# A change to a kernel

A Trainium2 kernel in raw Bass. Each change is traced through the code before it is run; then its result is given, and at the end why.

## The inputs

The reference program's inputs, by name, type and shape:

~~~text
x: float32 [8, 256, 128, 128]
L0_conv_offset_w: float32 [8, 256, 3, 3]
L0_conv_offset_b: float32 [8]
L0_conv_mod_w: float32 [4, 256, 3, 3]
L0_conv_mod_b: float32 [4]
L0_conv_kv_w: float32 [512, 256, 1, 1]
L0_conv_kv_b: float32 [512]
L0_conv_out_w: float32 [256, 256, 1, 1]
L0_conv_out_b: float32 [256]
L1_conv_weight: float32 [256, 1]
L1_conv_bias: float32 [256, 1]
~~~

## The kernel

This version passes the check below. Parts that the changes do not touch are left out, as marked.

~~~python
from contextlib import ExitStack
import concourse.bass as bass
from concourse import mybir
ALU = mybir.AluOpType
ACT = mybir.ActivationFunctionType
AX_X = mybir.AxisListType.X
F32 = mybir.dt.float32
U32 = mybir.dt.uint32
P = 128
C, H, W = 256, 128, 128
PIX = H * W
CC = C // P
G = 4
CG = C // G
NTAP = 9
NO = 3 * G
NT = NTAP * NO
NA = C + NT
ROWS = 4
BP = ROWS * W
BLOCKS = H // ROWS
PAIRS = BLOCKS // 2
NJ = ROWS * G
PATCH = 4 * CG
ENT = 2 * CG
VROWS = H
VROW = G * W * ENT
IMG = VROWS * VROW
QR = 2 * ROWS
NQ = H // QR
NH = NJ // 2
RING = 4
SHORT = 2
SAMP_FREE = 4
GRAM_FULL = 3
# ... lines 36 to 43 stand in the diff
MAGIC = 12582912.0
def newton_factors():
    low, factors = (EPS_Z / (4 * GZ)) ** 0.5, []
    while low < 1 - 1e-9:
        f = min(2.6, 3 / (1 + low + low * low)) ** 0.5
        factors.append(f)
        low = min(f * r * (3 - (f * r) ** 2) / 2 for r in (low, 1.0))
    return factors
FACTORS = newton_factors()
def deform_zca_kernel(nc, B, x, wA, biasA, bias_off, wO, bias_o, w_z, bias_z, out):
    v2 = [nc.dram_tensor(f"v2_{j}", [IMG], F32, kind="Internal").ap() for j in range(2)]
    x1 = nc.dram_tensor("x1", [B, CC, P, PIX], F32, kind="Internal").ap()
    x_v = x.rearrange("b (c p) h w -> b p c (h w)", p=P)
    out_v = out.rearrange("b (c p) h w -> b p c (h w)", p=P)
    x1_v = x1.rearrange("b c p n -> b p c n")
    v2_flat = [v.rearrange("(a n) -> a n", a=1) for v in v2]
    v2_rows = [v.rearrange("(r x e) -> x r e", x=W, e=ENT) for v in v2]
    ctx = ExitStack()
    with ctx:
        def sb(name, shape, dt=F32):
            return ctx.enter_context(nc.sbuf_tensor(name, shape, dt))
        def ps(name):
            return ctx.enter_context(nc.psum_tensor(name, [P, 512], F32))
        def sem(name):
            return ctx.enter_context(nc.semaphore(name))
        ident = sb("ident", [P, P])
        shift = sb("shift", [P, 3, P])
        avg8 = sb("avg8", [P, P])
# ... lines 72 to 88 left out
        weight = sb("weight", [P, H * G * 4])
        xa_mem = [sb(f"xa_mem{m}", [P, CC, 2, BP]) for m in range(2)]
        vring = [sb(f"vring{m}", [P, QR + 1, G, 2, CG]) for m in range(2)]
        index_now = [sb(f"index_now{n}", [P, NJ], U32) for n in range(RING)]
        patch = [sb(f"patch{n}", [P, NJ, PATCH]) for n in range(RING)]
        samp_mem = sb("samp_mem", [P, 2, ROWS, C])
        sampT = sb("sampT", [P, CC, BP])
        xr_mem = [sb(f"xr_mem{m}", [P, CC, 2, BP]) for m in range(2)]
        x1T = sb("x1T", [P, ROWS, CC, P + 1])
        gram = sb("gram", [P, B, CC, P + 1])
        xs_mem = sb("xs_mem", [P, CC, 2, BP])
        bst = sb("bst", [P, CC, BLOCKS, 6])
# ... lines 101 to 108 left out
        xa = [[mem[:, :, j, :] for j in range(2)] for mem in xa_mem]
        xs = [xs_mem[:, :, j, :] for j in range(2)]
        xr = [[mem[:, :, j, :] for j in range(2)] for mem in xr_mem]
# ... lines 112 to 122 left out
        st_ld = sem("st_ld")
        st_used = sem("st_used")
        st0_used = sem("st0_used")
# ... lines 126 to 128 left out
        row_full = [[sem(f"row_full{j}{r}") for r in range(ROWS)] for j in range(2)]
# ... lines 130 to 168 left out
        piece_ld = [sem(f"piece_ld{j}") for j in range(NY)]
        y_mm = sem("y_mm")
        y_add = sem("y_add")
        y_st = [sem(f"y_st{j}") for j in range(NY)]
# ... lines 173 to 178 left out
        def area(base, at, n):
            return base[:, at:at + n]
        def alone(eng):
            eng.sem_inc(passed, 1)
# ... lines 183 to 191 left out
        def pairs(eng, pair, unrolled=False):
# ... lines 193 to 203 left out
        def ends(i):
            return isinstance(i, int) and i == 0, isinstance(i, int) and i == PAIRS - 1
        def ago(k, p, g, i, m, q, j):
            jk = (j - k) % 2
            d = (k - j + jk) // 2
            mk = (m + d) % 2
            if g is None or d == 0:
                return None if g is None else (g, i, m, q, jk)
            if isinstance(i, int) and i < d:
                return None if p is None else (p, PAIRS + i - d, mk, (PAIRS + i - d) // 2, jk)
            dq = (d - m + mk) // 2
            return g, i - d, mk, q - dq if dq else q, jk
        def stays(b, i):
            return isinstance(b, int) and isinstance(i, int) and b == 0 and i < HELD
        def xa_turn(b, q):
            return (b * (PAIRS // 2) + q - HELD // 2) * 16 + 16
        def samples_turn(b, i, j):
            if isinstance(b, int) and isinstance(i, int) and b == i == j == 0:
                return 0
            return (b * PAIRS + i) * 4 + 2 * j - 1
        def x1_turn(b, i, j):
            end = isinstance(b, int) and isinstance(i, int) and (b, i, j) == (B - 1, PAIRS - 1, 1)
            return (b * PAIRS + i) * 4 + 2 * j + (1 if end else 2)
        def conv_of(a, s, i, m, q):
            return (s, 0, 0, 0) if ends(i)[1] else (a, i + 1, 1 - m, q + m)
        held_two = [p_n[:, :, :].rearrange("p j e -> p (j e)").rearrange("p (c n) -> p c n", c=CC)
                    for p_n in patch]
        held = [two[:, :, k * (2 * BP):(k + 1) * (2 * BP)] for two in held_two for k in range(2)]
# ... lines 232 to 237 stand in the diff
        weight_now = psI[:, 512 - 2 * NJ * 4:512]
        total = psI[:, 0:NH // 2 * CG].rearrange("p (t e) -> p t e", e=CG)
        block = ctx.enter_context(nc.Block())
        gm = area(small, 0, CC * B).rearrange("p (c b) -> p c b", b=B)
        rs = area(small, 16, CC * B).rearrange("p (c b) -> p c b", b=B)
        sums = area(small, 32, CC * B).rearrange("p (c b) -> p c b", b=B)
        st2 = area(small, 48, CC * B * 2).rearrange("p (c b k) -> p c b k", b=B, k=2)
        g_b = area(small, 80, CC * B).rearrange("p (c b) -> p c b", b=B)
        a_b = area(small, 96, CC * B).rearrange("p (c b) -> p c b", b=B)
        d_b = area(small, 112, CC * B).rearrange("p (c b) -> p c b", b=B)
        mu = area(small, 128, CC)
        gmu = area(small, 136, CC * B).rearrange("p (c b) -> p c b", b=B)
        cst = area(small, 152, CC * B).rearrange("p (c b) -> p c b", b=B)
        tr = area(small, 168, CC)
        rtr = area(small, 172, CC)
        srt = area(small, 176, CC)
        var = area(small, 184, CC * B).rearrange("p (c b) -> p c b", b=B)
        scr = area(taps_all, 0, CC * B * P).rearrange("p (c b n) -> p c b n", b=B, n=P)
        cov = area(biasB, 0, CC * P).rearrange("p (c n) -> p c n", n=P)
        Y = area(x1T_all, 256, CC * P).rearrange("p (c n) -> p c n", n=P)
        Z = area(x1T_all, 512, CC * P).rearrange("p (c n) -> p c n", n=P)
        T = area(x1T_all, 768, CC * P).rearrange("p (c n) -> p c n", n=P)
        rowsT = area(sampT_all, 0, CC * 4 * P).rearrange("p (c k n) -> p c k n", k=4, n=P)
        dg = area(wB_all, 0, CC * P).rearrange("p (c n) -> p c n", n=P)
        pw = area(wB_all, 256, CC * P).rearrange("p (c n) -> p c n", n=P)
# ... lines 263 to 276 stand in the diff
        P_ROWS = P_STATS[B - 1] + 1
        P_GRAM = {0: P_STATS[0] + 1, B - 1: P_ROWS + CC}
        P_CROSS = P_GRAM[B - 1] + CC
        P_TRACE = P_CROSS + CC
        P_PW = P_TRACE + 1
        P_CST = P_PW + CC
        @block.sync
        def _(eng):
            for dst, src in ((wA_sb[:, :, :], wA.rearrange("(c p) n -> p c n", p=P)),
                             (wO_sb[:, :, :], wO.rearrange("(c p) n -> p c n", p=P)),
                             (biasA_sb[:, :], biasA.partition_broadcast(P)),
                             (off_b[:, :], bias_off.partition_broadcast(P)),
                             (bo_sb[:, :], bias_o), (wz_sb[:, :], w_z), (bz_sb[:, :], bias_z)):
                eng.dma_start(dst, src).then_inc(const_ld, 16)
            for n, store in enumerate((*v_st, *x1_st)):
                eng.dma_start(opening[:, n, :], bias_o).then_inc(store, 16)
            def pixels(b, i):
                return x_v[bass.ds(b, 1), :, :, bass.ds(eng.snap(i * (2 * BP)), 2 * BP)]\
# ... lines 295 to 303 stand in the diff
            def load_a(b, i, m):
                if stays(b, i):
                    return
                src = pixels(b, i)
                eng.wait_ge(row_full[1][ROWS - 1], b * PAIRS + i)
                alone(eng)
                eng.dma_start(xa_mem[m][:, :, :, :].rearrange("p c j n -> p c (j n)"), src)\
                   .then_inc(xa_ld[m], 16)
            def load_r(b, i, m, q):
                src = pixels(b, i)
                eng.wait_ge(x1_st[m], (b * (PAIRS // 2) + q) * 16 + 16)
                alone(eng)
                eng.dma_start(xr_mem[m][:, :, :, :].rearrange("p c j n -> p c (j n)"), src)\
                   .then_inc(xr_ld[m], 16)
            def image(p, g, a, s):
                if a is None and g is None:
                    for i in AGAIN:
                        eng.dma_start(passing[i - HELD], x_v[s, :, :, i * (2 * BP):(i + 1) * (2 * BP)])\
                           .then_inc(piece_ld[i], 16)
                    for n in range(RING):
                        eng.dma_start(held_two[n], x_v[s, :, :, n * (4 * BP):(n + 1) * (4 * BP)])\
                           .then_inc(piece_ld[2 * n], 16)
                    for i in range(2 * RING, HELD):
                        if i >= HELD - 2:
                            eng.wait_ge(st0_used, i - (HELD - 2) + 1)
                            alone(eng)
                        eng.dma_start(held[i], x_v[s, :, :, i * (2 * BP):(i + 1) * (2 * BP)])\
                           .then_inc(piece_ld[i], 16)
# ... lines 332 to 345 stand in the diff
                pairs(eng, pair, g is None)
            def first_conv():
                load_a(0, 0, 0)
            run(eng, image, first_conv)
            for j in range(2):
                eng.wait_ge(psG_full[j], B * PAIRS + GRAM_FULL)
# ... lines 352 to 364 stand in the diff
        def _(eng):
            eng.memset(taps[:, 0, 0, :], 0.0).then_inc(setup_v, 1)
            eng.memset(x1T[:, :, :, :], 1.0).then_inc(setup_v, 1)
            eng.memset(gram[:, :, :, :], 0.0).then_inc(setup_v, 1)
            eng.memset(vring[0][:, QR, :, 0, :], 0.0).then_inc(setup_v, 1)
            eng.memset(vring[1][:, QR, :, 0, :], 0.0).then_inc(setup_v, 1)
            eng.wait_ge(consts, 11)
            eng.wait_ge(const_ld, 16 * 7)
            eng.wait_ge(setup_v, 5)
            eng.tensor_tensor(grid[:, :, :], grid[:, :, :],
                              off_b[:, 0:2 * G].unsqueeze(1).to_broadcast([P, H, 2 * G]), ALU.add)\
               .then_inc(setup_v, 1)
            eng.tensor_scalar(first_patch[:, :, :], first_patch[:, :, :], float(W * ENT), None, ALU.mult)\
# ... lines 378 to 389 stand in the diff
                def step(ins):
                    nonlocal count
                    count += 1
                    ins.then_inc(st_v, 1)
                    eng.wait_ge(st_v, b * NS + count)
# ... lines 395 to 402 stand in the diff
                    agg = eng.bn_aggr(mv[:, c, :], bst[:, c, :, :].rearrange("p n s -> p (n s)"))
                step(agg)
                step(eng.tensor_tensor(msq[:, :], mv[:, :, 0], mv[:, :, 0], ALU.mult))
                step(eng.tensor_tensor(mv[:, :, 1], mv[:, :, 1], msq[:, :], ALU.add))
                eng.wait_ge(psI_full, b * 2 + 1)
                pg = psI[:, 0:CC * 2].rearrange("p (c k) -> p c k", k=2)
                step(eng.tensor_copy(mean_x[:, :], pg[:, :, 0]))
                step(eng.tensor_tensor(msq[:, :], mean_x[:, :], mean_x[:, :], ALU.mult))
                eng.tensor_tensor(rstd_x[:, :], pg[:, :, 1], msq[:, :], ALU.subtract)\
                   .then_inc(psI_free, 1)
                eng.wait_ge(psI_free, b * 2 + 2)
                step(eng.tensor_scalar(rstd_x[:, :], rstd_x[:, :], 0.0, EPS_GN, ALU.max, ALU.add))
                eng.wait_ge(st_a, b + 1)
                step(eng.reciprocal(rstd_x[:, :], rstd_x[:, :]))
                assert count == NS
                for c in range(CC):
                    eng.tensor_scalar(wB[:, c, :], wA_sb[:, c, :], rstd_x[:, c:c + 1],
                                      None, ALU.mult).then_inc(w_ready, 1)
                    eng.tensor_copy(mean_bc[:, c, :], mean_x[:, c:c + 1].to_broadcast([P, P]))\
                       .then_inc(w_ready, 1)
                eng.wait_ge(psI_full, b * 2 + 2)
                eng.tensor_tensor(biasB[:, :], biasA_sb[:, :], psI[:, 0:NA], ALU.subtract)\
                   .then_inc(psI_free, 1)
                eng.wait_ge(psI_free, b * 2 + 3)
            def conv_out(b, i, m, q, j, rows, wide, shared=False):
                top = ends(i)[0]
                for r in rows:
                    k, row = r % 2, j * ROWS + r
                    eng.wait_ge(row_full[j][r], b * PAIRS + i + 2)
# ... lines 432 to 435 left out
                    dst = vring[m][:, row + 1, :, 0, :]
# ... lines 437 to 443 left out
                    elif row == 0:
                        eng.tensor_tensor(taps[:, 1 - m, QR + 1, :], bank[:, C:NA], biasB[:, C:NA],
                                          ALU.add)
                    elif row == QR - 1:
                        eng.tensor_tensor(taps[:, 1 - m, 0, :], bank[:, C:NA], biasB[:, C:NA],
                                          ALU.add)
                    ins = eng.tensor_tensor(taps[:, m, row + 1, :], bank[:, C:NA], biasB[:, C:NA],
                                            ALU.add)
                    if not (shared and row == QR - 1):
                        ins.then_inc(psA_free[k], 1)
# ... lines 454 to 464 left out
            def place(b, q, wide):
# ... lines 466 to 474 left out
                eng.tensor_tensor(a, pq[:, :, 0:2 * G], grid[:, bass.ds(q * QR, QR), :], ALU.add)\
# ... lines 476 to 495 left out
                eng.scalar_tensor_tensor(
                    index[:, bass.ds(q * (QR * G), QR * G)].rearrange("p (r g) -> p r g", g=G),
# ... lines 498 to 513 left out
                wv = weight[:, bass.ds(q * (QR * G * 4), QR * G * 4)]\
# ... lines 515 to 522 left out
            def weights_in(i):
                eng.tensor_copy(weight_now, weight[:, bass.ds(i * (2 * NJ * 4), 2 * NJ * 4)])\
                   .then_inc(w_now, 1)
            def sample(b, i, m, q, j, h):
# ... lines 527 to 529 left out
                mine = patch[n][:, h * NH:(h + 1) * NH, :]
                turn = b * PAIRS + i + 1
                half = samp[j][:, 2 * h:2 * h + 2, :].rearrange("p r (g e) -> p (r g) e", g=G)
                for u in range(2):
                    t = u * (NH // 2)
                    part = mine[:, t:t + NH // 2, :].rearrange("p t (k e) -> p t k e", e=CG)
                    at = ((j * 2 + h) * NH + t) * 4
                    w4 = weight_now[:, at:at + NH // 2 * 4].rearrange("p (t k) -> p t k", k=4)
                    for v in range(2):
                        two = part[:, 2 * v:2 * v + 2, 0:3, :]
# ... lines 540 to 544 left out
                    elif h == 1 or j == 1:
# ... lines 546 to 548 left out
                    eng.tensor_tensor(total, part[:, :, 3, :],
# ... lines 550 to 552 left out
                    eng.tensor_tensor(total, part[:, :, 2, :], total, ALU.add).then_inc(added[j][h][u][0], 1)
                    eng.wait_ge(added[j][h][u][0], turn)
                    eng.tensor_tensor(total, part[:, :, 1, :], total, ALU.add).then_inc(added[j][h][u][1], 1)
                    eng.wait_ge(added[j][h][u][1], turn)
                    if h == u == 0 and not (isinstance(b, int) and isinstance(i, int) and b == i == 0):
                        eng.wait_ge(psT_free[CC - 1], samples_turn(b, i - 1, j) + SAMP_FREE + 1)
                    eng.tensor_tensor(half[:, t:t + NH // 2, :], part[:, :, 0, :], total, ALU.add)\
# ... lines 560 to 567 left out
            def gram_add(b, i):
                eng.wait_ge(psG_full[1], b * PAIRS + i + 1 + GRAM_FULL)
                eng.wait_ge(psG_free, b * PAIRS + i + 1)
                gb = gram[:, bass.ds(b, 1), :, :].rearrange("p a c n -> p (a c n)")
                eng.tensor_tensor(gb, gb, psG[:, 0:CC * (P + 1)], ALU.add).then_inc(psG_free, 1)
            done = 0
            def step(ins):
                nonlocal done
                done += 1
                ins.then_inc(wh_v, 1)
                eng.wait_ge(wh_v, done)
            def images_in(lo, hi):
# ... lines 580 to 583 left out
                step(eng.tensor_scalar(st2[:, :, lo:hi, 0], sums[:, :, lo:hi], 1.0 / PIX, None, ALU.mult))
# ... lines 585 to 588 left out
                step(eng.tensor_scalar(st2[:, :, lo:hi, 1], var[:, :, lo:hi], 1.0 / PIX, None, ALU.mult))
# ... lines 590 to 602 left out
                step(eng.scalar_tensor_tensor(d_b[:, :, lo:hi], g_b[:, :, lo:hi], float(PIX),
                                              a_b[:, :, lo:hi], ALU.mult, ALU.add))
                if final:
                    step(eng.tensor_reduce(mu, d_b, AX_X, ALU.add))
                    step(eng.tensor_scalar(mu, mu, -1.0 / (B * PIX), None, ALU.mult))
# ... lines 608 to 613 left out
                if final:
                    for c in range(CC):
# ... lines 616 to 619 left out
                        step(eng.tensor_scalar(T[0:1, c, :], psT[c][0:1, 3 * P:4 * P], -float(B * PIX),
# ... lines 621 to 627 left out
                        if b == 0:
                            step(eng.tensor_scalar(cov[:, c, :], psA[k % 2][:, 0:P], rs[:, c, b:b + 1],
                                                   None, ALU.mult))
                        else:
                            step(eng.scalar_tensor_tensor(cov[:, c, :], psA[k % 2][:, 0:P],
                                                          rs[:, c, b:b + 1], cov[:, c, :],
                                                          ALU.mult, ALU.add))
            def image(p, g, a, s):
                if a is None and g is None:
                    for i in (*AGAIN, *range(HELD)):
                        src = held[i] if i < HELD else passing[i - HELD]
                        if not (i < 2 * RING and i % 2):
                            eng.wait_ge(piece_ld[i], 16)
                        for c in range(CC):
                            for n in range(2):
                                ins = eng.bn_stats(bst[:, c, i * 2 + n, :], src[:, c, n * BP:(n + 1) * BP])
                        ins.then_inc(st0_used, 1)
                    return
                def pair(i, m, q):
                    first, last = ends(i)
                    ca, ci, cm, cq = conv_of(a, s, i, m, q)
                    prepare = last and ca is not None
                    if last and a is not None and s is None:
                        eng.memset(taps[:, m, QR + 1, :], 0.0).then_inc(edge, 1)
                    for j in range(2):
                        if g is not None:
                            sample(g, i, m, q, j, 0)
                        if ca is not None and not (prepare and j == 0):
# ... lines 656 to 662 stand in the diff
                            take_stats(s, i + 1, j)
                        done = ago(4, p, g, i, m, q, j)
                        if j == 1 and done is not None:
                            gram_add(*done[:2])
                        if ca is not None and not (prepare and j == 0):
                            conv_out(ca, ci, cm, cq, j, (2, 3), g is None, a is not None)
                        if a is not None and j == 1:
                            place(a, i, g is None)
                        if a is not None and j == 0 and not prepare:
                            sum_taps(a, i, m, s is not None)
                        two = ago(2, p, g, i, m, q, j)
                        if two is not None:
                            residual(*two)
                        if j == 1:
                            if last and a is not None:
                                weights_in(0)
# ... lines 679 to 684 stand in the diff
                                sum_taps(a, i, m, s is not None)
                    if a is None and s is None and isinstance(i, int) and i == 1:
                        images_in(0, B - 1)
                pairs(eng, pair)
                if a is None and s is None:
                    residual(g, PAIRS - 1, 1, PAIRS // 2 - 1, 0)
                    gram_add(g, PAIRS - 2)
                    residual(g, PAIRS - 1, 1, PAIRS // 2 - 1, 1)
                    gram_add(g, PAIRS - 1)
            def first_conv():
                prep(0)
                for j in range(2):
                    conv_out(0, 0, 0, 0, j, range(ROWS), True)
            run(eng, image, first_conv)
            images_in(B - 1, B)
            for c in range(CC):
                eng.wait_ge(wh_p, P_CROSS + c)
                step(eng.tensor_tensor(cov[:, c, :], cov[:, c, :], psO[c][:, 0:P], ALU.add))
                step(eng.scalar_tensor_tensor(cov[:, c, :], cov[:, c, :], 1.0 / (B * PIX),
                                              same16[:, :], ALU.mult, ALU.mult))
                step(eng.scalar_tensor_tensor(cov[:, c, :], ident[:, :], EPS_Z, cov[:, c, :],
                                              ALU.mult, ALU.add))
                step(eng.tensor_tensor(Y[:, c, :], cov[:, c, :], ident[:, :], ALU.mult))
            step(eng.tensor_reduce(tr, Y, AX_X, ALU.add))
            mark["w_trace"] = done
            eng.wait_ge(wh_p, P_TRACE)
            step(eng.tensor_copy(tr, psI[:, 0:CC]))
            mark["w_root"] = done
# ... lines 713 to 718 left out
            for n, f in enumerate(FACTORS):
# ... lines 720 to 722 left out
                                             ALU.add).then_inc(ns_t, 1)
                for c in range(CC):
                    eng.wait_ge(ns_zt, n * CC + c + 1)
                    eng.tensor_scalar(Y[:, c, :], psT[c][:, 0:P], f, None, ALU.mult)
                    ins = eng.tensor_scalar(Z[:, c, :], psO[c][:, 0:P], f, None, ALU.mult)
                ins.then_inc(ns_new, 1)
            eng.wait_ge(ns_new, len(FACTORS) + 1)
            eng.wait_ge(wh_a, 3)
            step(eng.reciprocal(srt, srt))
            for c in range(CC):
                step(eng.tensor_scalar(dg[:, c, :], ident[:, :], wz_sb[:, c:c + 1], None, ALU.mult))
            mark["w_root_of_cov"] = done
            for c in range(CC):
                eng.wait_ge(wh_p, P_PW + c)
                step(eng.tensor_scalar(pw[:, c, :], psA[c][:, 0:P], srt[:, c:c + 1], None, ALU.mult))
                step(eng.tensor_scalar(gmu[:, c, :], g_b[:, c, :], mu[:, c:c + 1], None, ALU.add))
            mark["w_pw"] = done
            for c in range(CC):
                eng.wait_ge(wh_p, P_CST + CC - 1)
                step(eng.tensor_scalar(cst[:, c, :], psG[:, c * B:(c + 1) * B], -1.0,
                                       bz_sb[:, c:c + 1], ALU.mult, ALU.add))
            with eng.Fori(0, B) as b:
                eng.wait_ge(y_add, b * NY + Y_FREE)
                for c in range(CC):
                    eng.tensor_scalar(amap[:, c, :], pw[:, c, :], rs[:, c, bass.ds(b, 1)], None,
                                      ALU.mult).then_inc(map_v, 1)
                    eng.tensor_copy(cnow[:, c:c + 1], cst[:, c, bass.ds(b, 1)]).then_inc(map_v, 1)
                eng.wait_ge(map_v, (b + 1) * (2 * CC))
# ... lines 751 to 759 stand in the diff
        @block.gpsimd
        def _(eng):
            for free in (st_used, *row_full[0], *row_full[1], *psO_free,
                         *psO_full, psG_free, *psA_free, psI_free, v_dup):
                eng.sem_inc(free, 1)
            for free in (*sampled[0], *sampled[1]):
                eng.sem_inc(free, 2)
            for free in psT_free:
                eng.sem_inc(free, SAMP_FREE)
            eng.sem_inc(y_add, Y_FREE)
            for gram_end in psG_full:
                eng.sem_inc(gram_end, GRAM_FULL)
            eng.memset(ident[:, :], 0.0).then_inc(zeros, 1)
            eng.memset(shift[:, :, :], 0.0).then_inc(zeros, 1)
            eng.memset(avg8[:, :], 1.0 / GN1).then_inc(zeros, 1)
            eng.memset(same16[:, :], 1.0).then_inc(zeros, 1)
            eng.wait_ge(zeros, 4)
            eng.affine_select(out=ident[:, :], in_=ident[:, :], compare_op=ALU.not_equal, fill=1.0,
                              base=0, pattern=[[-1, P]], channel_multiplier=1).then_inc(consts, 1)
            for d in range(3):
                eng.affine_select(out=shift[:, d, :], in_=shift[:, d, :], compare_op=ALU.not_equal,
                                  fill=1.0, base=1 - d, pattern=[[-1, P]],
                                  channel_multiplier=1).then_inc(consts, 1)
            done = 4
            for m, g in ((avg8, GN1), (same16, GZ)):
                eng.affine_select(out=m[:, :], in_=m[:, :], compare_op=ALU.is_ge, fill=0.0, base=0,
                                  pattern=[[-g, P // g], [0, g]],
                                  channel_multiplier=1).then_inc(consts, 1)
# ... lines 788 to 799 left out
            def gather(b, k, i, m, j):
# ... lines 801 to 803 left out
                alone(eng)
                for t in range(NJ):
                    if t == NH:
                        eng.wait_ge(psG_full[j], b * PAIRS + i + GRAM_FULL - 2)
                        alone(eng)
                    eng.indirect_dma_start(
                        out=patch[n][:, t, :], out_offset=None, in_=v2_flat[k],
                        in_offset=bass.IndirectOffsetOnAxis(ap=index_now[n][:, t:t + 1], axis=1),
                    ).then_inc(got[n][t // NH], 16)
            with eng.Fori(0, B // 2) as h:
                for k in range(2):
# ... lines 815 to 817 left out
                    alone(eng)
# ... lines 819 to 875 left out
        def _(eng):
            eng.wait_ge(consts, 11)
            eng.wait_ge(const_ld, 16 * 7)
            def prep(b):
# ... lines 880 to 885 left out
                for c in range(CC):
                    mm = eng.matmul(psI[:, 0:NA], mean_bc[:, c, :], wB[:, c, :],
                                    start=(c == 0), stop=(c == CC - 1))
                mm.then_inc(psI_full, 1)
            def conv_rows(b, i, m, q, j, rows, wide):
                if j == 0 and 0 in rows and not stays(b, i):
                    eng.wait_ge(xa_ld[m], xa_turn(b, q))
                for r in rows:
                    k = r % 2
                    free = (b * PAIRS + i) * 4 + 2 * j + r // 2 + (0 if wide else 1)
                    if not (isinstance(free, int) and free == 0):
                        eng.wait_ge(psA_free[k], free)
                    for c in range(CC):
                        row = held[i][:, c, (j * ROWS + r) * W:(j * ROWS + r + 1) * W] if stays(b, i) \
                            else xa[m][j][:, c, r * W:(r + 1) * W]
                        mm = eng.matmul(conv_bank[wide][r][:, 0:NA], row,
                                        wB[:, c, :], start=(c == 0), stop=(c == CC - 1))
                    mm.then_inc(row_full[j][r], 1)
            def offsets(b, q, more, wide):
# ... lines 905 to 907 left out
                for dx in range(3):
                    mm = eng.matmul(off_now[wide], shift[:, dx, :], tsum[:, :, dx * NO:(dx + 1) * NO],
                                    start=(dx == 0), stop=(dx == 2))
                mm.then_inc(off_full, 1)
            def turn_samples(b, i, m, q, j):
                for h in range(2):
                    eng.wait_ge(sampled[j][h], b * PAIRS + i + 3)
                for c in range(CC):
                    eng.wait_ge(psT_free[c], samples_turn(b, i, j) + SAMP_FREE)
                    for r in range(ROWS):
                        mm = eng.transpose(psT[c][:, r * W:(r + 1) * W],
                                           samp[j][:, r, c * P:(c + 1) * P], ident[:, :])
                    mm.then_inc(psT_full[c], 1)
            def out_conv(b, i, m, q, j):
                for h in range(CC):
                    eng.wait_ge(psT_free[h], samples_turn(b, i, j) + SAMP_FREE + 1)
                for o in range(CC):
                    eng.wait_ge(psO_free[o], (b * PAIRS + i) * 2 + j + 1)
                    for h in range(CC):
                        mm = eng.matmul(psO[o][:, :], wO_sb[:, h, o * P:(o + 1) * P],
                                        sampT[:, h, :], start=(h == 0), stop=(h == CC - 1))
                    mm.then_inc(psO_full[o], 1)
            def turn_x1(b, i, m, q, j):
                for o in range(CC):
                    eng.wait_ge(psO_free[o], (b * PAIRS + i) * 2 + j + 2)
                for h in range(2):
                    eng.wait_ge(psT_free[h], x1_turn(b, i, j) + SAMP_FREE)
                    for r in range(2):
                        for c in range(CC):
                            at = (r * CC + c) * P
                            row = 2 * h + r
                            mm = eng.transpose(psT[h][:, at:at + P],
                                               xr[m][j][:, c, row * W:(row + 1) * W], ident[:, :])
                    mm.then_inc(psT_full[h], 1)
            def gram_block(b, i, m, q, j):
# ... lines 943 to 947 left out
                for c in range(CC):
                    for r in range(ROWS):
                        mm = eng.matmul(psG[:, c * (P + 1):(c + 1) * (P + 1)], x1T[:, r, c, 0:P],
                                        x1T[:, r, c, :], start=(opens and c == 0 and r == 0),
                                        stop=(closes and c == CC - 1 and r == ROWS - 1))
                mm.then_inc(psG_full[j], 1)
            def image(p, g, a, s):
                if a is None and g is None:
                    return
                def pair(i, m, q):
                    first, last = ends(i)
                    ca, ci, cm, cq = conv_of(a, s, i, m, q)
                    prepare = last and ca is not None
                    for j in range(2):
# ... lines 962 to 965 left out
                        if g is None:
                            if prepare and j == 0:
                                prep(ca)
                            if j == 0:
                                conv(range(ROWS))
# ... lines 971 to 974 left out
                        else:
# ... lines 976 to 989 left out
                                turn_samples(*one)
                            if three is not None:
                                gram_block(*three)
                            if not alongside:
                                prep(ca)
                                conv(range(ROWS))
                    if a is None and s is None and isinstance(i, int) and i == 1:
                        images_in_tensor(eng, 0, B - 1)
                pairs(eng, pair, g is None)
                if a is None and s is None:
                    end = PAIRS - 1, 1, PAIRS // 2 - 1
                    turn_x1(g, PAIRS - 2, 0, PAIRS // 2 - 1, 1)
                    out_conv(g, *end, 0)
                    turn_samples(g, *end, 1)
                    gram_block(g, PAIRS - 2, 0, PAIRS // 2 - 1, 1)
                    turn_x1(g, *end, 0)
                    out_conv(g, *end, 1)
                    gram_block(g, *end, 0)
                    turn_x1(g, *end, 1)
                    gram_block(g, *end, 1)
            def first_conv():
                prep(0)
                for j in range(2):
                    conv_rows(0, 0, 0, 0, j, range(ROWS), True)
            run(eng, image, first_conv)
            whiten_tensor(eng)
            with eng.Fori(0, B) as b:
# ... lines 1017 to 1027 stand in the diff
            def root(b):
                eng.wait_ge(st_v, b * 7 + 6)
                eng.activation(rstd_x[:, :], rstd_x[:, :], ACT.Sqrt).then_inc(st_a, 1)
            def root_of_images(lo, hi):
                eng.wait_ge(wh_v, mark["w_variance", lo])
                eng.activation(var[:, :, lo:hi], var[:, :, lo:hi], ACT.Sqrt).then_inc(wh_a, 1)
            def dup(b, i, m, j, rows):
                low = j * ROWS + rows[0]
                eng.wait_ge(v_row, (b * PAIRS + i) * QR + low + len(rows))
                if low == 0:
                    eng.activation(vring[m][:, 0, :, 0, :], vring[1 - m][:, QR, :, 0, :], ACT.Copy)\
                       .then_inc(v_dup, 1)
                eng.activation(vring[m][:, low:low + len(rows), :, 1, :],
                               vring[m][:, low + 1:low + len(rows) + 1, :, 0, :], ACT.Copy)\
                   .then_inc(v_dup, 1)
            def v_store(b, k, i, m):
                row = eng.snap(i * (2 * NJ))
                eng.wait_ge(v_dup, (b * PAIRS + i) * 5 + 6)
                eng.dma_start(v2_rows[k][:, bass.ds(row, 2 * NJ), :],
                              vring[m][:, 0:QR, :, :, :].rearrange("p r g k e -> p (r g) (k e)"))\
                   .then_inc(v_st[m], 16)
            def samples_out(b, i, m, q, j):
                eng.wait_ge(psO_full[CC - 1], (b * PAIRS + i) * 2 + j + 1)
                for h in range(CC):
                    eng.wait_ge(psT_full[h], samples_turn(b, i, j) + 1)
                    eng.activation(sampT[:, h, :], psT[h][:, :], ACT.Copy).then_inc(psT_free[h], 1)
            def x1_store(b, i, m):
                at = eng.snap(i * (2 * BP))
                bb = eng.snap(b) if not isinstance(b, int) else b
                for o in range(CC):
                    eng.wait_ge(psO_free[o], (b * PAIRS + i) * 2 + 3)
                eng.dma_start(x1_v[bass.ds(bb, 1), :, :, bass.ds(at, 2 * BP)]
# ... lines 1060 to 1069 left out
            def indices(b, i, m, j):
# ... lines 1071 to 1073 left out
                eng.activation(index_now[n][:, :], index[:, bass.ds((i * 2 + j) * NJ, NJ)], ACT.Copy)\
# ... lines 1075 to 1078 left out
            def image(p, g, a, s, k):
                def pair(i, m, q):
                    first, last = ends(i)
                    ca, ci, cm, cq = conv_of(a, s, i, m, q)
                    prepare = last and ca is not None
                    for j in range(2):
                        if not last:
                            if g is not None:
                                indices(g, i + 1, 1 - m, j)
                        elif a is not None:
# ... lines 1089 to 1101 left out
                        if ca is not None:
                            dup(ca, ci, cm, j, (2, 3))
                            if j == 1:
                                v_store(ca, 1 - k if last else k, ci, cm)
# ... lines 1106 to 1108 left out
                            samples_out(*one)
                    if a is None and s is None and isinstance(i, int) and i == 1:
                        root_of_images(0, B - 1)
                pairs(eng, pair)
                if a is None and s is None:
                    end = PAIRS - 1, 1, PAIRS // 2 - 1
                    x1_out(g, PAIRS - 2, 0, PAIRS // 2 - 1, 1)
                    x1_store(g, PAIRS - 2, 0)
                    samples_out(g, *end, 1)
                    x1_out(g, *end, 0)
                    x1_out(g, *end, 1)
                    x1_store(g, PAIRS - 1, 1)
            root(0)
            for j in range(2):
                for rows in ((0, 1), (2, 3)):
                    dup(0, 0, 0, j, rows)
            v_store(0, 0, 0, 0)
            image(None, None, 0, 1, 0)
            image(None, 0, 1, 2, 1)
            image(0, 1, 2, 3, 0)
            with eng.Fori(1, B // 2 - 1) as h:
                for k in range(2):
                    image(h * 2 + k - 1, h * 2 + k, h * 2 + k + 1, h * 2 + k + 2, 1 - k)
            image(B - 3, B - 2, B - 1, None, 1)
            image(B - 2, B - 1, None, None, None)
            root_of_images(B - 1, B)
            eng.wait_ge(wh_v, mark["w_root"])
            eng.activation(srt, tr, ACT.Sqrt).then_inc(wh_a, 1)
# ... lines 1137 to 1144 stand in the diff
    import numpy as np
    import concourse.bacc as bacc
    from concourse.bass_utils import run_bass_kernel_spmd
    arr = lambda a: np.ascontiguousarray(a)
    B = x.shape[0]
    heads = C // 32
    perm = np.arange(C).reshape(heads // G, G, 32).transpose(1, 0, 2).reshape(-1)
    order = np.arange(2 * G).reshape(G, 2).T.reshape(-1)
    kv_w = np.asarray(L0_conv_kv_w)[C:, :, 0, 0][perm]
    kv_b = np.asarray(L0_conv_kv_b)[C:][perm]
    taps = np.concatenate([np.asarray(L0_conv_offset_w)[order], np.asarray(L0_conv_mod_w)])
    off_b = np.concatenate([np.asarray(L0_conv_offset_b)[order], np.asarray(L0_conv_mod_b)])
    arrays = {
        "x_dram": arr(x),
        "wA_dram": arr(np.concatenate([kv_w.T, taps.transpose(1, 2, 3, 0).reshape(C, NT)], 1)),
        "biasA_dram": arr(np.concatenate([kv_b, np.zeros(NT, kv_b.dtype)])),
        "bias_off_dram": arr(off_b),
        "wO_dram": arr(np.asarray(L0_conv_out_w)[:, :, 0, 0].T[perm]),
        "bias_o_dram": arr(np.asarray(L0_conv_out_b).reshape(CC, P).T),
        "w_z_dram": arr(np.asarray(L1_conv_weight).reshape(CC, P).T),
        "bias_z_dram": arr(np.asarray(L1_conv_bias).reshape(CC, P).T),
    }
    nc = bacc.Bacc("TRN2", target_bir_lowering=False, num_devices=1)
    args = [nc.dram_tensor(n, a.shape, mybir.dt.from_np(a.dtype), kind="ExternalInput").ap()
            for n, a in arrays.items()]
    out = nc.dram_tensor("out_dram", x.shape, F32, kind="ExternalOutput").ap()
    deform_zca_kernel(nc, B, *args, out)
    r = run_bass_kernel_spmd(nc, [arrays], core_ids=[0])
    return r.results[0]["out_dram"]
~~~

## The check

Each version is built for the chip and then run in the instruction-level simulator with its race detector on. The run must end, and the outputs must be finite and agree with the reference within bounds. A version can fail by a data race, a semaphore race, a deadlock, NaN or inf, wrong values, a read of memory that it has not written, or a refusal by the build. The simulator fills memory that was never written with NaN and refuses most reads of bytes that still belong to an earlier tile.

## Change 1, to the kernel above

~~~diff
--- before.py
+++ after.py
@@ -36,8 +36,8 @@
 Y_FREE = 3
 HELD = 12
 AGAIN = tuple(range(HELD, PAIRS))
-YB = 4 * BP
-NY = CC * PIX // YB
+YB = 2 * BP
+NY = PIX // YB
 GN1 = 8
 GZ = 16
 EPS_GN, EPS_Z = 1e-5, 1e-4
@@ -232,6 +232,7 @@
         held += [mem[:, :, :, :].rearrange("p c j n -> p c (j n)") for mem in (*xr_mem, *xa_mem)]
         passing = [mem[:, :, :, :].rearrange("p c j n -> p c (j n)") for mem in (*xa_mem, xs_mem)]
         passing += [samp_mem[:, :, :, :].rearrange("p j r n -> p (j r n)").rearrange("p (c n) -> p c n", c=CC)]
+        second = [passing[n] for n in (2, 3, 0, 1)]
         conv_bank = {False: (*psA, *psA), True: (*psA, *psO)}
         off_now = {wide: conv_bank[wide][ROWS - 1][:, NA:NA + QR * NO]
                    .rearrange("p (r o) -> p r o", o=NO) for wide in (False, True)}
@@ -263,14 +264,12 @@
         amap = area(mean_all, 0, CC * P).rearrange("p (c n) -> p c n", n=P)
         i15 = area(wB_all, 512, P)
         cnow = area(biasB, CC * P, CC)
-        y_buf = [mem[:, :, :, :].rearrange("p c j n -> p (c j n)") for mem in (*xa_mem, xs_mem)]
+        y_buf = [mem[:, :, :, :].rearrange("p c j n -> p c (j n)") for mem in (*xa_mem, xs_mem)]
         y_buf += [v[:, half * ROWS:(half + 1) * ROWS, :, :, :].rearrange("p r g k e -> p (r g k e)")
-                  for v in vring for half in range(2)]
-        y_buf += [weight[:, :]]
-        y_buf += [area(p_n[:, :, :].rearrange("p j e -> p (j e)"), k * YB, YB)
-                  for p_n in patch for k in range(2)]
-        y_half = [j // (PIX // YB) for j in range(NY)]
-        y_at = [j % (PIX // YB) * YB for j in range(NY)]
+                  .rearrange("p (c n) -> p c n", c=CC) for v in vring for half in range(2)]
+        y_buf += [weight[:, :].rearrange("p (c n) -> p c n", c=CC)]
+        y_buf += [area(p_n[:, :, :].rearrange("p j e -> p (j e)"), k * CC * YB, CC * YB)
+                  .rearrange("p (c n) -> p c n", c=CC) for p_n in patch for k in range(2)]
         y_bank = ((*psO, *psA), (*psT, psI, psG))
         mark = {}
         P_STATS = {0: 1, B - 1: CC * (B - 1) + 2}
@@ -295,9 +294,7 @@
                     .rearrange("a p c n -> (a p) c n")
             def load_s(b, i):
                 src = pixels(b, i)
-                if isinstance(b, int) and isinstance(i, int) and (b, i) == (1, 0):
-                    eng.wait_ge(st0_used, len(AGAIN))
-                eng.wait_ge(st_used, (b - 1) * PAIRS + i + 1)
+                eng.wait_ge(st_used, (b - 2) * PAIRS + i + 1)
                 alone(eng)
                 eng.dma_start(xs_mem[:, :, :, :].rearrange("p c j n -> p c (j n)"), src)\
                    .then_inc(st_ld, 16)
@@ -332,14 +329,28 @@
                     for n in range(RING):
                         eng.sem_inc(piece_ld[2 * n + 1], 16)
                     return
+                def load_second(n):
+                    eng.wait_ge(st0_used, len(AGAIN) if n < 2 else PAIRS + max(n - 3, 0))
+                    if n in (2, 3):
+                        eng.wait_ge(row_full[1][ROWS - 1], PAIRS - 2 + n)
+                    alone(eng)
+                    eng.dma_start(second[n % 4], x_v[1, :, :, n * (2 * BP):(n + 1) * (2 * BP)])\
+                       .then_inc(piece_ld[(n + HELD) % PAIRS], 16)
                 def pair(i, m, q):
                     first, last = ends(i)
                     ca, ci, cm, cq = conv_of(a, s, i, m, q)
+                    if g is None and first:
+                        for n in range(2):
+                            load_second(n)
+                    if g is None and last:
+                        for n in range(2, PAIRS):
+                            load_second(n)
+                        eng.wait_ge(st0_used, 2 * PAIRS)
                     if ca is not None:
                         load_a(ca, ci, cm)
-                    if s is not None and first:
+                    if g is not None and s is not None and first:
                         load_s(s, 0)
-                    if s is not None and not last:
+                    if g is not None and s is not None and not last:
                         load_s(s, i + 1)
                     if g is not None:
                         load_r(g, i, m, q)
@@ -352,13 +363,13 @@
                 eng.wait_ge(x1_st[j], B * (PAIRS // 2) * 16 + 16)
                 eng.wait_ge(v_st[j], B * (PAIRS // 2) * 16 + 16)
             for j in range(NY):
-                eng.dma_start(y_buf[j], x1_v[0, :, y_half[j], y_at[j]:y_at[j] + YB]).then_inc(piece_ld[j], 16)
+                eng.dma_start(y_buf[j], x1_v[0, :, :, j * YB:(j + 1) * YB]).then_inc(piece_ld[j], 16)
             with eng.Fori(1, B) as b:
                 for j in range(NY):
                     eng.wait_ge(y_st[j], b * 16)
                     alone(eng)
-                    eng.dma_start(y_buf[j], x1_v[bass.ds(b, 1), :, y_half[j], y_at[j]:y_at[j] + YB]
-                                  .rearrange("a p n -> (a p) n")).then_inc(piece_ld[j], 16)
+                    eng.dma_start(y_buf[j], x1_v[bass.ds(b, 1), :, :, j * YB:(j + 1) * YB]
+                                  .rearrange("a p c n -> (a p) c n")).then_inc(piece_ld[j], 16)
             for j in range(NY):
                 eng.wait_ge(y_st[j], B * 16)
         @block.vector
@@ -378,12 +389,19 @@
                .then_inc(setup_v, 1)
             eng.wait_ge(setup_v, 7)
             def take_stats(b, i, j):
-                eng.wait_ge(st_ld, ((b - 1) * PAIRS + i) * 16 + 16)
+                eng.wait_ge(st_ld, ((b - 2) * PAIRS + i) * 16 + 16)
                 for c in range(CC):
                     ins = eng.bn_stats(bst[:, c, bass.ds(i * 2 + j, 1), :]
                                        .rearrange("p a s -> p (a s)"), xs[j][:, c, :])
                 if j == 1:
                     ins.then_inc(st_used, 1)
+            def second_stats():
+                for n in range(PAIRS):
+                    eng.wait_ge(piece_ld[(n + HELD) % PAIRS], 32)
+                    for c in range(CC):
+                        for k in range(2):
+                            ins = eng.bn_stats(bst[:, c, n * 2 + k, :], second[n % 4][:, c, k * BP:(k + 1) * BP])
+                    ins.then_inc(st0_used, 1)
             NS = 7
             def prep(b):
                 count = 0
@@ -395,8 +413,10 @@
                 first = isinstance(b, int) and b == 0
                 if first:
                     eng.wait_ge(st0_used, PAIRS)
+                elif isinstance(b, int) and b == 1:
+                    eng.wait_ge(st0_used, 2 * PAIRS)
                 else:
-                    eng.wait_ge(st_used, b * PAIRS + 1)
+                    eng.wait_ge(st_used, (b - 1) * PAIRS + 1)
                 if not isinstance(b, int):
                     alone(eng)
                 for c in range(CC):
@@ -656,7 +676,9 @@
                             conv_out(ca, ci, cm, cq, j, (0, 1), g is None)
                         if g is not None:
                             sample(g, i, m, q, j, 1)
-                        if s is not None and first:
+                        if g is None:
+                            pass
+                        elif s is not None and first:
                             take_stats(s, j, 0)
                             take_stats(s, j, 1)
                         elif s is not None and not last:
@@ -679,6 +701,8 @@
                             elif not last and g is not None:
                                 weights_in(i + 1)
                         if prepare and j == 0:
+                            if g is None:
+                                second_stats()
                             prep(ca)
                             conv_out(ca, ci, cm, cq, j, range(ROWS), g is None)
                             if a is not None:
@@ -751,9 +775,9 @@
                 alone(eng)
                 for j in range(NY):
                     eng.wait_ge(y_mm, b * NY + j + 1)
-                    c = y_half[j]
-                    for k in range(YB // 512):
-                        part = y_buf[j][:, k * 512:(k + 1) * 512]
+                    for k in range(CC * YB // 512):
+                        c, at = k // (YB // 512), k % (YB // 512) * 512
+                        part = y_buf[j][:, c, at:at + 512]
                         ins = eng.scalar_tensor_tensor(part, y_bank[j % 2][k][:, :],
                                                        cnow[:, c:c + 1], part, ALU.add, ALU.add)
                     ins.then_inc(y_add, 1)
@@ -1017,11 +1041,12 @@
                 eng.wait_ge(map_v, (b + 1) * (2 * CC))
                 alone(eng)
                 for j in range(NY):
-                    eng.wait_ge(piece_ld[j], b * 16 + 32)
+                    eng.wait_ge(piece_ld[j], b * 16 + 48)
                     eng.wait_ge(y_add, b * NY + j - 1 + Y_FREE)
-                    for k in range(YB // 512):
-                        mm = eng.matmul(y_bank[j % 2][k][:, :], amap[:, y_half[j], :],
-                                        y_buf[j][:, k * 512:(k + 1) * 512], start=True, stop=True)
+                    for k in range(CC * YB // 512):
+                        c, at = k // (YB // 512), k % (YB // 512) * 512
+                        mm = eng.matmul(y_bank[j % 2][k][:, :], amap[:, c, :],
+                                        y_buf[j][:, c, at:at + 512], start=True, stop=True)
                     mm.then_inc(y_mm, 1)
         @block.scalar
         def _(eng):
@@ -1137,8 +1162,8 @@
             with eng.Fori(0, B) as b:
                 for j in range(NY):
                     eng.wait_ge(y_add, b * NY + j + 1 + Y_FREE)
-                    eng.dma_start(out_v[bass.ds(b, 1), :, y_half[j], y_at[j]:y_at[j] + YB]
-                                  .rearrange("a p n -> (a p) n"), y_buf[j])\
+                    eng.dma_start(out_v[bass.ds(b, 1), :, :, j * YB:(j + 1) * YB]
+                                  .rearrange("a p c n -> (a p) c n"), y_buf[j])\
                        .then_inc(y_st[j], 16)
 def kernel(x, L0_conv_offset_w, L0_conv_offset_b, L0_conv_mod_w, L0_conv_mod_b, L0_conv_kv_w,
            L0_conv_kv_b, L0_conv_out_w, L0_conv_out_b, L1_conv_weight, L1_conv_bias):
~~~

### Trace

**1. The diff in order.**
- Constants: `YB` goes from 4*BP=2048 to 1024; `NY = PIX // YB` = 16, as before (2*16384/2048 = 16).
- `second` = [xs_mem, samp_mem, xa_mem0, xa_mem1], drawn from `passing`.
- `y_buf` entries become [P, CC, 1024]; `y_half` and `y_at` are removed.
- `load_s` drops its (1,0) wait and counts `st_used` from image 2.
- Sync gains `load_second`, using `st0_used`, `row_full[1][3]` and `piece_ld`; `load_s` now needs `g is not None`.
- Sync's final loads take both channel halves per piece.
- Vector: `take_stats` is rebased, `second_stats` is added, `prep` waits change, and the g-None stage skips `take_stats`.
- Final loops on vector and tensor index c and at, and the scalar's store takes both channel halves per piece; the `piece_ld` wait becomes b*16+48.

**2. Shapes of the final phase.** `y_buf` counts 2 xa, 1 xs, 4 vring halves, 1 weight and 8 patch halves, which is 16 = NY. Elements per entry:
- xa: 2*1024.
- vring half: 4*4*2*64 = 2048.
- weight: 128*4*4 = 2048.
- patch: 16*256 = 4096, cut at 0 and 2048.

Each splits as c=2, n=1024. `x1_v[0, :, :, j*YB:(j+1)*YB]` is [P,2,1024], and j=15 ends at 16384. The ds forms use `"a p c n -> (a p) c n"`, with a of size 1, as `pixels` does. Shapes and bounds agree.

**3. Banks in the final phase.** k runs over CC*YB//512 = 4, giving (c,at) = (0,0), (0,512), (1,0), (1,512). `y_bank` rows hold four banks: psO×2, psA×2 and psT×2, psI, psG. Each matmul writes 512 fp32 columns, one 2 KiB bank, the limit the Trainium skill states in PSUM — Partial Sum Buffer. The vector uses the same k-to-bank map, and `cnow[:, c:c+1]` and `amap[:, c, :]` match channel half c. The vector add has one PSUM tensor input. `y_mm` and `y_add` still step once per j, so their counts stand.

**4. Image 0's use of the buffers.** AGAIN is 12..15, loaded into xa0, xa1, xs and samp. Pieces 0..7 sit in patch, 8 and 9 in xr, 10 in xa0 and 11 in xa1. The vector visits `(*AGAIN, *range(HELD))`, so `st0_used` = 4 means pieces 12..15 have been read, and 16 means all have. Each `piece_ld` stands at 16: by DMA, or by `eng.sem_inc(piece_ld[2 * n + 1], 16)` for 1, 3, 5 and 7.

**5. `load_second` n=0 and 1, at pair 0.** The wait is `st0_used >= 4`. Targets are xs (last held piece 14) and samp (piece 15); both reads are covered. Does something else write samp or xs during image 0's convolution? `sample` runs only for g not None, and `load_s` now does too. The printed lines show no other user, though buffer views in lines 101 to 122 are left out. `piece_ld[12]` and `[13]` reach 32.

**6. `load_second` n=2..15, at pair 15.** n=2 writes xa0, whose readers include the conv of (0,10) and of (0,14), the latter loaded by `load_a(0,14,0)`. `row_full[1][3]` begins at 1, and conv (0,i) brings it to i+2. The wait is PAIRS-2+2 = 16, so conv (0,14) is done. For n=3 the wait is 17, so conv (0,15), the last reader of xa1, is done. The increment rides the last matmul of row 3, j=1, and matmuls complete in program order (the Trainium skill, TensorE: Matmul & The Clock Gate), so all earlier rows are read.

Reuse: n=4 overwrites xs after `st0_used >= 17`, meaning n=0 was read. n=5 needs 18, n=6 needs 19 (n=2 read), n=15 needs 28 (n=11 read). Distance four holds for every trip; n=7..14 follow the same formula.

**7. `second_stats` waits.** Piece n waits `piece_ld[(n + 12) % 16] >= 32`: n=0 on 12, n=3 on 15, n=4 on 0, n=15 on 11. Could a wait be met by the wrong increment? The first 16 on each semaphore comes from image 0's DMA or the sync `sem_inc`; the second DMA is issued only after `st0_used` waits that follow those, or later on sync itself. Nothing else increments before the final phase, so 32 needs exactly both. Only one DMA per semaphore is in flight, as DMA: Bandwidth & Descriptors in the Trainium skill advises. bst index n*2+k covers 0..31, and inputs are 512 wide as before.

**8. Does the sync stall close a cycle?** At pair 15 sync waits for the vector up to `st0_used` 32. The vector reaches `second_stats` in pair 15, j=0, where `conv_out` and `sum_taps` are both skipped by `prepare`. Its earlier `conv_out(0,15)` needs the tensor conv of (0,15), which needs `load_a(0,15,1)`, issued by sync in pair 14. Conv (0,15) therefore completes without anything sync issues in pair 15, and 17 arrives. Tensor's `prep(1)` and scalar's root wait on the vector only after `second_stats`. `load_a(1,0,0)` comes after 32 and is needed only after `prep(1)`. The vector calls `pairs` without unrolling; `ends` treats the last pair as an int, so `second_stats` is emitted once there, provided the left-out `pairs` peels its ends, on which `prep` also relies. No cycle appears.

**9. Handover after image 1.** xa0 last holds n=14, xa1 n=15, xs n=12, samp n=13; all are read at 32. Sync holds 32 before `load_a(1,0,0)`, `load_a(1,1,1)` and `load_s(2,0)`. samp is next written by the vector itself, and `prep(1)` has waited `st0_used >= 2 * PAIRS`. That wait also orders bst before `bn_aggr`. The earlier `bn_aggr` readers of bst were closed by `step(agg)` in `prep(0)`.

**10. Rebased counts.** `st_used` starts at 1. `load_s(2,0)` waits 1, `load_s(2,1)` waits 2, `load_s(3,0)` waits 17, after sixteen image-2 pieces. `take_stats(2,0)` waits `st_ld` 16; for (3,0) it is 272, matching the 17th load. `prep(2)` waits (2-1)*16+1 = 17. The removed (1,0) wait is replaced by the one in `load_second`. `xa_turn(1,0)` = (8-6)*16+16 = 48: loads (0,12), (0,14) and (1,0), unaffected because `load_second` increments `piece_ld`, not `xa_ld`.

**11. `piece_ld` at the end.** It stands at 32 before the final loads, so b=0 needs 48; `b * 16 + 48` agrees, and b=B-1 gives B*16+32, which is the total. Final loads into xa and xs still follow the `x1_st` and `v_st` waits. The added `alone` calls increment `passed`, of which no wait is printed.

**12. Weighing.** No fault was found. The riskiest new access is the DMA of piece n=3 into xa_mem1 while image 0 still convolves from it; `eng.wait_ge(row_full[1][ROWS - 1], PAIRS - 2 + n)` with 17 closes it. The residual risk is a hidden alias or use of samp_mem or xs_mem in lines left out. The forecast is that the version passes.

Verdict before the run: it passes the check (chance of passing: 87 in 100).

### Result

The version passed the check. It also gave the right result on a Trainium2 chip.

## Why change 1 passed

A near version failed with a semaphore race:

~~~text
SemaphoreRace: DVE (I-774) waits for semaphore $213 piece_ld0 >= 16, which can be met by SP (I-67) (incremented it to 16) and also by SP (I-85) (incremented it to 32): on hardware the wait may pass after either.
~~~

From that version to this one:

~~~diff
--- before.py
+++ after.py
@@ -336,5 +336,5 @@
                     alone(eng)
                     eng.dma_start(second[n % 4], x_v[1, :, :, n * (2 * BP):(n + 1) * (2 * BP)])\
-                       .then_inc(piece_ld[n], 16)
+                       .then_inc(piece_ld[(n + HELD) % PAIRS], 16)
                 def pair(i, m, q):
                     first, last = ends(i)
@@ -398,5 +398,5 @@
             def second_stats():
                 for n in range(PAIRS):
-                    eng.wait_ge(piece_ld[n], 32)
+                    eng.wait_ge(piece_ld[(n + HELD) % PAIRS], 32)
                     for c in range(CC):
                         for k in range(2):
~~~

The easiest break is a semaphore shared between image 0's pieces and the second image's. `load_second(0)` is issued in pair 0, as soon as `st0_used` reaches `len(AGAIN)` = 4. At that point the vector has read only pieces 12 to 15 and may not have passed its `eng.wait_ge(piece_ld[i], 16)` for piece 0.

The near version incremented `piece_ld[n]`, so `load_second(0)` could raise `piece_ld0` while that wait still stood. The message says so: DVE waits for `piece_ld0 >= 16`, which SP I-67 or SP I-85 can meet. I-67 is likely piece 0's load and I-85 `load_second(0)`; the message gives only ids.

`.then_inc(piece_ld[(n + HELD) % PAIRS], 16)` sends n = 0 and 1 to semaphores 12 and 13, whose 16-waits precede the fourth `st0_used` increment. n = 2 and 3 use 14 and 15; n = 4 is the first to reach semaphore 0, after `st0_used >= 17`. The wait in `second_stats` turns its index the same way.

The rule behind the message: a wait must not be satisfiable by an increment it does not count, unless that increment is ordered after the wait or after the increments that the wait counts. The DMA page adds that two DMAs in flight on one semaphore can fill the count with partial completions; stale data in the near version on a chip is possible, but that was not run.

The trace in hindsight. Steps 4 to 7 decided it, but the decisive pairing stayed implicit. Step 7 asks "Could a wait be met by the wrong increment?" and answers for the 32-waits; it never sets the vector's 16-waits on `piece_ld` against the second load. Steps 4 and 5 hold the needed fact: `st0_used` = 4 means pieces 12 to 15 are read, so semaphores 12 and 13 are past their 16-waits.

Recounted: n=6 needs 19, n=15 needs 28, `row_full` reaches 16 and 17, `xa_turn(1,0)` is 48, final `piece_ld` wait starts at 48.

Steps 5 and 8 rested on left-out lines (other views of the buffers; `pairs`). The pass and the right result on the chip showed no fault from either.

To carry over. When a change lets a second round of DMAs reuse the per-piece semaphores of a first, check that every wait on the first round's value has passed, or that the increments it counts have landed, before the second increment can be issued, not only that the second round's wait needs both.
